# A change to a kernel

A Trainium2 kernel in raw Bass. Each change is traced through the code before it is run; then its result is given, and at the end why.

## The inputs

The reference program's inputs, by name, type and shape:

~~~text
x: float32 [32, 64, 128]
ctx_1024: float32 [32, 1601, 128]
mask_BxS2_bf1: bool [32, 1601]
L0_xattn_self_out_w: float32 [128, 128]
L0_xattn_self_out_b: float32 [128]
L0_xattn_cross_in_w: float32 [384, 128]
L0_xattn_cross_in_b: float32 [384]
L0_xattn_cross_out_w: float32 [128, 128]
L0_xattn_cross_out_b: float32 [128]
L0_xattn_ln1_g: float32 [128]
L0_xattn_ln1_b: float32 [128]
L0_xattn_ln2_g: float32 [128]
L0_xattn_ln2_b: float32 [128]
L0_xattn_ln3_g: float32 [128]
L0_xattn_ln3_b: float32 [128]
L0_xattn_ffn_w1: float32 [512, 128]
L0_xattn_ffn_b1: float32 [512]
L0_xattn_ffn_w2: float32 [128, 512]
L0_xattn_ffn_b2: float32 [128]
L0_attn_Wq: float32 [128, 128]
L0_attn_Wk: float32 [128, 128]
L0_attn_Wv: float32 [128, 128]
L0_attn_Wo: float32 [128, 128]
L0_attn_fmq_w: float32 [16, 16]
L0_attn_fmq_b: float32 [16]
L0_attn_fmk_w: float32 [16, 16]
L0_attn_fmk_b: float32 [16]
L0_attn_rms_w: float32 [16]
L0_ffn_Wr: float32 [128, 8]
L0_ffn_br: float32 [8]
L0_ffn_W1: float32 [8, 128, 192]
L0_ffn_b1: float32 [8, 192]
L0_ffn_W2: float32 [8, 192, 128]
L0_ffn_b2: float32 [8, 128]
L1_xattn_Wq: float32 [1024, 128]
L1_xattn_Wkv: float32 [2048, 128]
L1_xattn_Wout: float32 [128, 1024]
L1_xattn_b_out: float32 [128]
L1_attn_wq: float32 [128, 128]
L1_attn_bq: float32 [128]
L1_attn_wk: float32 [128, 128]
L1_attn_bk: float32 [128]
L1_attn_wv: float32 [128, 128]
L1_attn_bv: float32 [128]
L1_attn_wg: float32 [128, 128]
L1_attn_bg: float32 [128]
L1_attn_wo: float32 [128, 128]
L1_attn_bo: float32 [128]
L1_attn_wd: float32 [16, 128]
L1_attn_bd: float32 [16]
L1_attn_gamma: float32 [128]
L1_attn_beta: float32 [128]
L1_ffn_Wr: float32 [128, 8]
L1_ffn_br: float32 [8]
L1_ffn_W1: float32 [8, 128, 512]
L1_ffn_b1: float32 [8, 512]
L1_ffn_W2: float32 [8, 128, 512]
L1_ffn_b2: float32 [8, 512]
L1_ffn_W3: float32 [8, 512, 128]
L1_ffn_b3: float32 [8, 128]
~~~

## The kernel

This version passes the check below. Parts that the changes do not touch are left out, as marked.

~~~python
from contextlib import ExitStack
import numpy as np
import concourse.bass as bass
from concourse import mybir
P = 128
B, L, D = 32, 64, 128
S = 1601
PAIRS = B // 2
G = 4
GROUPS = PAIRS // G
H = 16
HD = D // H
# ... lines 13 to 15 left out
XD = 64
# ... lines 17 to 19 left out
E = 8
F0 = 512
F1 = 192
F2 = 512
U1 = E * F1 // P
FT = F2 // P
# ... lines 26 to 29 left out
GONE = -1.0e30
# ... lines 31 to 39 left out
AX = mybir.AxisListType.X
STAGES = 8
def layout(items):
    at, n = {}, 0
    for name, w in items:
        at[name] = (n, w)
# ... lines 46 to 56 left out
R_AT, R_N = layout(R_ITEMS)
# ... lines 58 to 108 left out
    t["dist"] = np.clip(np.arange(L)[None] - (p % L)[:, None], 0, None)
    return np.concatenate([np.asarray(t[n], np.float32).reshape(P, w) for n, w in C_ITEMS], 1)
# ... lines 111 to 117 stand in the diff
        c = Shared()
        c.nc, c.A, c.out = nc, A, out
        c.sem = lambda name: ctx.enter_context(nc.semaphore(name))
        sb = lambda name, shape, dt=F32: ctx.enter_context(nc.sbuf_tensor(name, shape, dt))
        c.ps = ctx.enter_context(nc.psum_tensor("banks", [P, 8, 512], F32))
# ... lines 123 to 127 left out
        c.xT = sb("xT", [P, PAIRS + 1, D])
# ... lines 129 to 131 left out
        c.one = sb("one", [P, 1])
# ... lines 133 to 137 left out
        c.ARENA = 33000
        c.arena = sb("arena", [P, c.ARENA])
        def W(name, a=0, b=None):
            s, n = W_AT[name]
            return c.w[:, s + a:s + (n if b is None else b)]
# ... lines 143 to 145 left out
        def C(name, a=0, b=None):
            s, n = C_AT[name]
            return c.c[:, s + a:s + (n if b is None else b)]
        c.W, c.R, c.C = W, R, C
# ... lines 150 to 157 stand in the diff
            sems = []
            def new_sem(name):
# ... lines 160 to 162 left out
            run_segment(c, [part(c) for part in segment], last=left == 0 or n == len(segments) - 1)
            nc.clear_and_free_semaphores(sems)
            nc.all_engine_barrier()
            if left == 0:
                break
def run_segment(c, parts, last):
# ... lines 169 to 175 stand in the diff
                fn = m.engines.get(kind)
                if fn is None:
                    continue
                for s, v in m.before:
# ... lines 180 to 182 left out
        def _(sp):
            run("sp", sp)
            if last:
                for s, v in before:
                    sp.wait_ge(s, v)
                sp.dma_start(c.out.rearrange("(i b) l d -> (b l) i d", b=2), c.x[:]).then_inc(c.stored, 16)
                sp.wait_ge(c.stored, 16)
        @block.tensor
        def _(pe):
            run("pe", pe)
        @block.vector
        def _(dve):
            run("dve", dve)
        @block.scalar
        def _(act):
            run("act", act)
        @block.gpsimd
        def _(pool):
            run("pool", pool)
class Carver:
    def __init__(self, c):
        self.c, self.at = c, 0
    def f32(self, *shape):
        n = int(np.prod(shape))
        v = self.c.arena[:, self.at:self.at + n]
        self.at += n
        assert self.at <= self.c.ARENA, self.at
        if len(shape) > 1:
            names = "abcdef"[:len(shape)]
            v = v.rearrange(f"p ({' '.join(names)}) -> p {' '.join(names)}", **dict(zip(names[1:], shape[1:])))
        return v
    def bf16(self, *shape):
        return self.two_bytes(BF16, *shape)
    def f16(self, *shape):
        return self.two_bytes(F16, *shape)
# ... lines 218 to 228 left out
def spread(ap, n, axis=2):
    if axis == 2:
        return ap.unsqueeze(2).to_broadcast([P, ap.shape[1], n])
    return ap.unsqueeze(1).to_broadcast([P, n, ap.shape[1]])
def setup(c):
    A = c.A
    m = Stage()
    constant = c.sem("constants_set")
    def sp(eng):
        eng.dma_start(c.w[:], A["weights"]).then_inc(c.loaded, 16)
        eng.dma_start(c.r[:], A["rows"]).then_inc(c.loaded, 16)
        eng.dma_start(c.c[:], A["consts"]).then_inc(c.loaded, 16)
        eng.dma_start(c.x[:], A["x"].rearrange("(i b) l d -> (b l) i d", b=2)).then_inc(c.loaded, 16)
# ... lines 242 to 247 left out
    m.engines = dict(sp=sp, pool=pool)
    m.after = [(c.loaded, 64), (constant, 5)]
# ... lines 250 to 257 left out
class Norm:
    def __init__(self, c, k, name, affine=None):
        self.c, self.affine = c, affine
        self.stats = k.f32(G, 6)
        self.mv = k.f32(G, 2)
        self.rstd = k.f32(G, 1)
        self.s_stats, self.s_mv, self.s_rstd = (c.sem(f"{name}_{n}") for n in ("stats", "mean_var", "rstd"))
        self.log = k.f32(G)
        self.s_log = c.sem(f"{name}_log")
        self.ready = c.sem(f"{name}_ready")
        if affine:
            self.s_n, self.s_g = c.sem(f"{name}_normed"), c.sem(f"{name}_scaled")
    def dve(self, eng, g, src, dst, wait=None):
# ... lines 271 to 278 left out
        last = self.s_n if self.affine else self.ready
# ... lines 280 to 296 left out
class Norms:
    def __init__(self, c, k, name):
        self.c = c
        self.stats, self.mv = k.f32(PAIRS, 6), k.f32(PAIRS, 2)
        self.var, self.rstd = k.f32(PAIRS), k.f32(PAIRS)
        self.s_stats, self.s_mv, self.s_var, self.s_rstd, self.ready = (
            c.sem(f"{name}_{n}") for n in ("stats", "mean_var", "var", "rstd", "normed"))
# ... lines 304 to 326 left out
class Turn:
    def __init__(self, c, name):
        self.c = c
        self.ps, self.ready = c.sem(f"{name}_psum"), c.sem(f"{name}_ready")
# ... lines 331 to 338 left out
class HeadMix:
    def __init__(self, c, k, name):
        self.c = c
        self.spread = k.f32(G, 2, H * L)
        self.pt = k.f32(G, 2 * 512)
        self.vals = k.f32(G, 2 * D)
        n = lambda s: c.sem(f"{name}_{s}")
        self.s_spread, self.s_vps, self.s_vals, self.s_scores = n("keys_spread"), n("values_psum"), n("values"), n("scores")
        self.s_ptps, self.s_pt, self.s_o = n("probs_turned_psum"), n("probs_turned"), n("heads_psum")
# ... lines 348 to 411 left out
def self_attention(c):
    m = Stage()
    k = Carver(c)
    N = PAIRS
    scale = D ** -0.5
# ... lines 417 to 523 left out
    def act(eng):
        def spread_keys(g):
            eng.wait_ge(s["xT"], g + 1)
            for h in range(4):
                eng.activation(keys[:, g * G:(g + 1) * G, :, h, :].rearrange("p i b q -> p (i b) q"),
                               grp(c.xT, g).rearrange("p (x q) -> p x q", q=L), ACT.Copy,
                               scale=c.C("head4")[:, h:h + 1]).then_inc(s["keys"], 1)
# ... lines 531 to 539 left out
        def all_exps(i):
# ... lines 541 to 543 left out
            eng.activation(all_e[:, i % 3, :].rearrange("p (x n) -> p x n", x=2), c.ps[:, bank:bank + 2, :], ACT.Exp,
                           scale=scale).then_inc(s["all_exps"], 1)
# ... lines 546 to 591 left out
    def dve(eng):
# ... lines 593 to 595 left out
        def held(i, h):
            bank = 2 * (i % 2)
            return c.ps[:, bank + h // 8, h % 8 * L:(h % 8 + 1) * L]
        def top(i):
            eng.wait_ge(s["all_exps"], i + 1)
            wait_if(eng, s["marked"], i - 1)
            for h in range(H):
                last = eng.max(m8[:, i % 2, h, :], held(i, h))
# ... lines 604 to 606 left out
        def mark(i):
# ... lines 608 to 610 left out
            for h in range(H):
                last = eng.match_replace(rest_e[:, i % 2, h * L:(h + 1) * L], m8[:, i % 2, h, :], held(i, h), GONE)
# ... lines 613 to 646 left out
    m.engines = dict(pe=pe, dve=dve, act=act, pool=pool)
    m.after = [(s["yT"], GROUPS)]
    return m
def cross_attention_0(c):
    m = Stage()
    scale = HD ** -0.5
# ... lines 653 to 660 left out
    qf, qt = k.f32(4, L), k.f32(4, L)
# ... lines 662 to 665 left out
    lt, unit = k.bf16(2, P), k.bf16(P)
    om, s1, rd = k.f32(4, L), k.f32(L), k.f32(L)
    sem = lambda n: c.sem(f"x0_{n}")
# ... lines 669 to 679 left out
    o_ps, o_masked, s1_made, f_ps, f_rec, f_out = (sem(f"o_{n}") for n in (
        "psum", "masked", "summed", "final_psum", "recip", "out"))
    chunks = [(0, 512), (512, 1024), (1024, 1536), (1536, S)]
    UNITS = 4
    flat = lambda a: a.rearrange("p s q -> p (s q)")
    def later(i, v, by):
        return i + (v + by) // UNITS, (v + by) % UNITS
    def unit_no(i, v):
        return i * UNITS + v
# ... lines 689 to 691 left out
    def sp(eng):
        def load_ctx(i, b):
            bb, made = i * 2 + b, i * 8 + 4 * b - 4
            wait_if(eng, v_ps, made)
            eng.dma_start(ctxT[:, b, :], c.A["ctxT"][bass.ds(bb, 1), :, :].rearrange("o d s -> (o d) s"))\
               .then_inc(ctx_loaded[b], 16)
        def spread_keys(i, b, sh):
            if sh == 0:
                eng.wait_ge(k_split, i * 8 + 4 * b + 4)
            wait_if(eng, st_ps, i * 28 + 14 * b + 7 * sh - 21)
            eng.wait_ge(k4_preset[b], 1)
            for s in (2 * sh, 2 * sh + 1):
                for t, src in ((0, kh), (1, kl), (2, kh)):
                    for rt in range(2):
                        to, at = L * rt + 2 * HD * t, L * rt + 2 * HD * s
                        eng.dma_start(k4[to:to + 2 * HD, b, s, 0:S], src[at:at + 2 * HD, 0:S])\
                           .then_inc(k4_loaded[b][sh], 16)
        load_ctx(0, 0)
        load_ctx(0, 1)
        spread_keys(0, 0, 0)
        spread_keys(0, 0, 1)
        def body(i, more):
            if more:
                load_ctx(i + 1, 0)
            spread_keys(i, 1, 0)
            spread_keys(i, 1, 1)
            if more:
                load_ctx(i + 1, 1)
                spread_keys(i + 1, 0, 0)
                spread_keys(i + 1, 0, 1)
        pairs(eng, body)
# ... lines 723 to 738 left out
            eng.tensor_tensor(flat(qt), flat(qhi), c.C("low").to_broadcast([P, 4 * L]), ALU.mult).then_inc(q_low, 1)
# ... lines 740 to 756 left out
    def pe(eng):
        held = {}
        def take_bank7(until):
            if held["until"] is not None:
                eng.wait_ge(*held["until"])
            held["until"] = until
        def keys(i, b, n):
# ... lines 764 to 767 left out
            eng.matmul(c.ps[:, 7, 0:z - a], c.W("c_wk"), ctxT[:, b, a:z], start=True, stop=True).then_inc(k_ps, 1)
        def values(i, b, n):
            take_bank7((v_made, i * 8 + 4 * b + n + 1))
            for kt in range(4 * n, min(4 * n + 4, KT)):
                w = P if kt < KT - 1 else KL
                mm = eng.matmul(c.ps[0:w, 7, (kt % 4) * P:(kt % 4 + 1) * P], ctxT[:, b, kt * P:kt * P + w],
                                c.W("c_wv"), start=True, stop=True)
            mm.then_inc(v_ps, 1)
# ... lines 776 to 782 stand in the diff
            take_bank7((q4b_made, unit_no(i, v) + 1))
            eng.wait_ge(l_made, unit_no(i, v) + 1)
            for s2 in range(2):
                o = c.ps[:, 7, s2 * P:(s2 + 1) * P]
# ... lines 787 to 797 stand in the diff
                eng.matmul(c.ps[r, 7, at:at + L], c.C(a), s1, start=True, stop=False)
                mm = eng.matmul(c.ps[r, 7, at:at + L], c.C(b), om[:, 3, :], start=False, stop=True)
            mm.then_inc(f_ps, 1)
        def maxima(i, v, a):
            b, sh = v // 2, v % 2
            n = unit_no(i, v)
            if a == 0:
                eng.wait_ge(k4_loaded[b][sh], i * NDMA + NDMA)
                eng.wait_ge(q_spread, i * 4 + 2 * b + 2)
            for rt in range(2):
                wait_if(eng, a_max, n * 14 + 2 * a + rt - 1)
                h = slice(rt * L, rt * L + L)
                if a < 6:
                    s, x = 2 * sh + a // 3, a % 3
                    mm = eng.matmul(c.ps[:, rt, :], q4a[h, b, s, :], k4[h, b, s, x * 512:(x + 1) * 512],
                                    start=True, stop=True)
                else:
                    for s2 in range(2):
                        mm = eng.matmul(c.ps[:, rt, s2 * KL:(s2 + 1) * KL], q4a[h, b, 2 * sh + s2, :],
                                        k4[h, b, 2 * sh + s2, 1536:S], start=True, stop=True)
                mm.then_inc(a_ps, 1)
# ... lines 819 to 867 left out
        maxima(0, 1, 0)
        maxima(0, 1, 1)
        scores(0, 0, 0)
        scores(0, 0, 1)
        def body(i, more):
# ... lines 873 to 904 stand in the diff
        pairs(eng, body)
        final(PAIRS - 1, UNITS - 1)
    def dve(eng):
# ... lines 908 to 914 stand in the diff
            for rt in range(2):
                eng.wait_ge(a_ps, n * 14 + 2 * a + rt + 1)
                if a < 6:
                    o = mxp[:, v % 2, a // 3, rt, a % 3:a % 3 + 1]
                    s = c.ps[:, rt, :]
                else:
                    o = mxp[:, v % 2, :, rt, 3]
                    s = c.ps[:, rt, 0:2 * KL].rearrange("p (s n) -> p s n", n=KL)
                eng.tensor_reduce(o, s, AX, ALU.max).then_inc(a_max, 1)
        def spread_max(i, v):
            n = unit_no(i, v)
            eng.wait_ge(a_max, n * 14 + 14)
            eng.tensor_reduce(mx, mxp[:, v % 2].rearrange("p s r x -> p (s r) x"), AX, ALU.max).then_inc(mx_made, 1)
# ... lines 928 to 930 left out
            eng.tensor_tensor(mxs[:, :, 1], mx, mxs[:, :, 0], ALU.subtract).then_inc(mx_low, 1)
# ... lines 932 to 934 left out
            eng.tensor_tensor(o, c.C("shift").rearrange("p (h d) -> p h d", h=2).unsqueeze(1).to_broadcast([P, 4, 2, HD]),
                              mxs.unsqueeze(3).to_broadcast([P, 4, 2, HD]), ALU.mult).then_inc(l_made, 1)
# ... lines 937 to 943 left out
            eng.tensor_tensor(om[:].rearrange("p h q -> p (h q)"), c.ps[:, 6, 0:4 * L], c.C("diag"),
                              ALU.mult).then_inc(o_masked, 1)
            eng.wait_ge(o_masked, n + 1)
            eng.tensor_reduce(s1, om[:, 0:3, :].rearrange("p h q -> p q h"), AX, ALU.add).then_inc(s1_made, 1)
        def final(i, v):
            n = unit_no(i, v)
            b, r = v // 2, slice(v % 2 * L, v % 2 * L + L)
            eng.wait_ge(f_ps, n + 1)
            eng.reciprocal(rd[r, :], c.ps[r, 7, L:2 * L]).then_inc(f_rec, 1)
            eng.wait_ge(f_rec, n + 1)
            eng.tensor_tensor(c.o[r, i, b * L:(b + 1) * L], c.ps[r, 7, 0:L], rd[r, :], ALU.mult).then_inc(f_out, 1)
        eng.tensor_copy(unit, c.C("ident")).then_inc(unit_made, 1)
        eng.memset(lt.rearrange("p s n -> p (s n)"), 0.0).then_inc(l_zero, 1)
        for b in range(2):
            eng.tensor_copy(k4[:, b].rearrange("p s n -> p (s n)"), c.C("ones").to_broadcast([P, 4 * (S + 1)]))\
# ... lines 959 to 967 left out
        def body(i, more):
            for v in range(UNITS):
                here = lambda by: more or v + by < UNITS
                old = i + v > 0
                for st in range(STEPS):
                    if st == 0 and old:
                        mask_mix(*later(i, v, -1))
                    if st < 5:
                        if here(1):
# ... lines 977 to 991 stand in the diff
    def act(eng):
        def keys(i, b, n):
# ... lines 994 to 996 left out
            eng.activation(kf[:, a:z], c.ps[:, 7, 0:z - a], ACT.Identity, bias=c.W("c_bk")).then_inc(k_copied, 1)
        def values(i, b, n):
# ... lines 999 to 1004 left out
            eng.activation(o, s, ACT.Copy).then_inc(v_made, 1)
        def exps(i, v, st):
# ... lines 1007 to 1010 left out
            eng.activation(pr[0:w, at % 4, :].rearrange("p (x n) -> p x n", x=2)[:, :, 0:n], c.ps[0:w, bank:bank + 2, 0:n],
                           ACT.Exp, scale=scale).then_inc(p_made, 1)
# ... lines 1013 to 1018 left out
        def body(i, more):
            for v in range(UNITS):
# ... lines 1021 to 1028 stand in the diff
                        elif more:
                            keys(i + 1, v // 2, n)
        pairs(eng, body)
    m.engines = dict(sp=sp, pool=pool, pe=pe, dve=dve, act=act)
    m.after = [(f_out, PAIRS * UNITS)]
# ... lines 1034 to 1165 left out
    m.engines = dict(pe=pe, dve=dve, act=act, pool=pool)
    m.after = [(s["x_ready"], GROUPS)]
    return m
def linear_attention(c):
    m = Stage()
    k = Carver(c)
    N = PAIRS
# ... lines 1173 to 1180 left out
    at = k.f32(2, 4, G * 2 * L)
# ... lines 1182 to 1258 left out
    def act(eng):
# ... lines 1260 to 1269 left out
        for g in range(GROUPS):
            eng.wait_ge(s["q_psum"], g + 1)
            for f in range(2):
                for h in range(2):
                    eng.activation(qs[:, g, f, :, h, :], cols(c.ps[:, 5, :]), ACT.Exp, scale=1.0 - 2.0 * f,
                                   bias=off[:, f, h:h + 1]).then_inc(s["q_made"], 1)
# ... lines 1276 to 1279 left out
        eng.activation(lg, ss, ACT.Ln, scale=1.0 / LD, bias=c.eps[:, 0:1]).then_inc(s["logs"], 1)
        eng.wait_ge(s["logs"], 1)
        eng.activation(rr, lg, ACT.Exp, scale=-0.5).then_inc(s["rstd"], 1)
# ... lines 1283 to 1287 left out
    def dve(eng):
        one = lambda n: c.W(n).to_broadcast([P, 2])
# ... lines 1290 to 1304 left out
        def squares(g):
# ... lines 1306 to 1311 left out
            eng.tensor_reduce(ss[:, g * G * LH:(g + 1) * G * LH], by_head(sq), AX, ALU.add).then_inc(s["sums"], 1)
# ... lines 1313 to 1319 left out
        for g in range(GROUPS):
            o = grp(on, g)
            eng.tensor_tensor(by_head(o), by_head(o), spread(rr[:, g * G * LH:(g + 1) * G * LH], LD), ALU.mult)\
               .then_inc(s["scaled"], 1)
            eng.wait_ge(s["scaled"], g + 1)
            o = o.rearrange("p (i d) -> p i d", d=D)
            eng.tensor_tensor(o, o, c.R("rms").unsqueeze(1).to_broadcast([P, G, D]), ALU.mult).then_inc(s["weighted"], 1)
# ... lines 1327 to 1329 left out
    m.engines = dict(pe=pe, dve=dve, act=act, pool=pool)
    m.after = [(s["x_ready"], GROUPS)]
    return m
def mixture(c, layer):
    m = Stage()
    nm = f"m{layer}"
# ... lines 1336 to 1346 stand in the diff
    xn = k.f32(N, D)
    stats, mv, var, rstd = k.f32(N, 6), k.f32(N, 2), k.f32(N), k.f32(N)
    lg, ex, sm, rs = k.f32(N, E), k.f32(N, E), k.f32(N), k.f32(N)
    NS = 6
    pr, rest, m8 = k.f32(N, E + NS), k.f32(N, E + NS), k.f32(N, 8)
    comb, combT = k.f32(N, E), k.f32(P)
    NH = 4
    hT = k.f32(NH, G * P)
    gate = k.f32(2, G * P) if layer == 2 else None
# ... lines 1356 to 1358 left out
    s = {n: c.sem(f"{nm}_{n}") for n in names}
    if layer == 1:
# ... lines 1361 to 1363 left out
    A = c.A
    last_use = {u: e for e in range(E) for u, _ in need(e)}
# ... lines 1366 to 1377 stand in the diff
                eng.wait_ge(s["normed"], i + 1)
                mm = eng.transpose(c.ps[:, g, j * P:(j + 1) * P], xn[:, i, :], c.C("ident"))
# ... lines 1380 to 1386 left out
        eng.wait_ge(s["w_loaded"], 16 * nw)
        def hidden(g, u):
            n = g * units + u
            w = slice(u * P, (u + 1) * P)
            wait_if(eng, s["hidden"], n - 1)
            if layer == 1:
# ... lines 1393 to 1400 stand in the diff
            eng.wait_ge(s["hidden"], g * units + need(e)[-1][0] + 1)
            for j in range(G):
                for x, (u, wo) in enumerate(need(e)):
                    mm = eng.matmul(c.ps[:, 4 + e % 2, j * P:(j + 1) * P], hT[:, (g * units + u) % NH, j * P:(j + 1) * P],
                                    w3[:, wo * D:(wo + 1) * D], start=x == 0, stop=x == len(need(e)) - 1)
            mm.then_inc(s["out_psum"], 1)
# ... lines 1407 to 1412 stand in the diff
                eng.wait_ge(s["bias_added"], g)
            r = slice(g * G * E, (g + 1) * G * E)
            eng.matmul(c.ps[:, 6, :], combT[r, :], bo[r, :], start=True, stop=True).then_inc(s["bias_psum"], 1)
# ... lines 1416 to 1450 left out
    def free_hidden(eng, n):
        v = n - NH
        if v >= 0:
            eng.wait_ge(s["out_psum"], v // units * E + last_use[v % units] + 1)
    def act(eng):
# ... lines 1456 to 1461 stand in the diff
            eng.wait_ge(s["combT_psum"], 1)
            eng.activation(combT, c.ps[:, 7, 0:P], ACT.Copy).then_inc(s["combT"], 1)
        def fold(f):
# ... lines 1465 to 1467 left out
            eng.activation(dst[:, 4 * t:4 * t + 4, :].rearrange("p (x h) d -> p h x d", h=2),
                           c.ps[:, 2:4, 0:2 * D].rearrange("p h (x d) -> p h x d", x=2), ACT.Copy).then_inc(q["folded"], 1)
        def turn_queries(g):
            eng.wait_ge(q["turned_psum"], g + 1)
            eng.activation(xT(g), c.ps[:, 2 + g % 2, :], ACT.Copy).then_inc(q["xT"], 1)
        folds = {(need(e)[-1][0] + 3): e for e in range(E)}
        for n in range(GROUPS * units):
# ... lines 1475 to 1477 left out
            if layer == 1 and n >= units and n % units == units - 1 and n // units > 0:
                turn_queries(n // units - 1)
            if n == need(1)[-1][0] + 2:
                weights()
            eng.wait_ge(s["hidden_psum"], n + 1)
            if layer == 1:
                free_hidden(eng, n)
# ... lines 1485 to 1501 stand in the diff
            eng.bn_stats(stats[:, i, :], c.x[:, i, :]).then_inc(s["stats"], 1)
        for i in range(N):
# ... lines 1504 to 1513 stand in the diff
        eng.wait_ge(s["biased"], 1)
        if layer == 2:
            eng.tensor_copy(pr[:, :, 0:E], lg).then_inc(s["probs"], 1)
        eng.tensor_reduce(sm, lg, AX, ALU.max).then_inc(s["max"], 1)
        eng.wait_ge(s["max"], 1)
        eng.tensor_tensor(lg, lg, spread(sm, E), ALU.subtract).then_inc(s["shifted"], 1)
        eng.wait_ge(s["exps"], 1)
        if layer == 1:
            eng.tensor_reduce(rs, ex, AX, ALU.add).then_inc(s["sums"], 1)
            eng.wait_ge(s["sums"], 1)
            eng.reciprocal(sm, rs).then_inc(s["recips"], 1)
            eng.wait_ge(s["recips"], 1)
            eng.tensor_tensor(pr[:, :, 0:E], ex, spread(sm, E), ALU.mult).then_inc(s["probs"], 1)
# ... lines 1527 to 1529 left out
        for i in range(N):
            last = eng.max(m8[:, i, :], pr[:, i, :])
        last.then_inc(s["top8"], 1)
        eng.wait_ge(s["top8"], 1)
        settle(c, eng)
        for i in range(N):
            last = eng.match_replace(rest[:, i, :], m8[:, i, :], pr[:, i, :], GONE)
        last.then_inc(s["marked"], 1)
        eng.wait_ge(s["marked"], 1)
        if layer == 1:
            eng.scalar_tensor_tensor(out=comb, in0=rest[:, :, 0:E], scalar=GONE / 2, in1=pr[:, :, 0:E], op0=ALU.is_le,
                                     op1=ALU.mult).then_inc(s["comb"], 1)
        else:
            eng.scalar_tensor_tensor(out=ex, in0=rest[:, :, 0:E], scalar=GONE / 2, in1=ex, op0=ALU.is_le,
                                     op1=ALU.mult).then_inc(s["chosen"], 1)
            eng.wait_ge(s["chosen"], 1)
            eng.tensor_reduce(rs, ex, AX, ALU.add).then_inc(s["sums"], 1)
            eng.wait_ge(s["sums"], 1)
# ... lines 1548 to 1553 stand in the diff
            eng.wait_ge(s["out_psum"], n + 1)
            wait_if(eng, s["out_added"], n)
            if e == 2:
                eng.wait_ge(s["bias_added"], g + 1)
# ... lines 1558 to 1564 stand in the diff
                eng.wait_ge(s["bias_psum"], g + 1)
                eng.wait_ge(s["out_added"], n + 1)
                x = c.x[:, g * G:(g + 1) * G, :].rearrange("p i d -> p (i d)")
                eng.tensor_tensor(x, c.ps[:, 6, :], x, ALU.add).then_inc(s["bias_added"], 1)
        def measure(g):
            eng.wait_ge(s["out_added"], g * E + E)
            q_norms.dve_measure(eng, g, lambda i: c.x[:, i, :])
        for g in range(GROUPS):
            for e in range(E):
                if layer == 2:
                    for f in range(FT):
                        n = g * units + e * FT + f
                        if f == 2 and n > 2:
                            results((n - FT) // units, e - 1 if e else E - 1)
# ... lines 1579 to 1585 stand in the diff
                    if g > 0 and e == 2:
                        measure(g - 1)
# ... lines 1588 to 1590 left out
        if layer == 1:
            measure(GROUPS - 1)
            q_norms.dve_apply(eng, GROUPS - 1, lambda i: c.x[:, i, :], lambda i: xn[:, i, :])
# ... lines 1594 to 1599 stand in the diff
    return mixture(c, 1)
def cross_attention_1(c):
    m = Stage()
    scale = XD ** -0.5
# ... lines 1604 to 1609 left out
    qf = c.y[:].rearrange("p (b i) d -> p b (i d)", b=2)
# ... lines 1611 to 1617 left out
    peak, per_peak, unit = k.f32(1), k.f32(1), k.f32(2, 1)
    ones, diag, row = k.f32(P), k.f32(P), k.f32(P)
# ... lines 1620 to 1625 left out
    sem = lambda n: c.sem(f"x1_{n}")
# ... lines 1627 to 1630 left out
    peaked, floored, inverse, units, diag_made = (sem(n) for n in ("ctx_peak", "peak_floored", "peak_inverse", "ctx_unit",
# ... lines 1632 to 1640 left out
    f_ps, out_made = sem("out_psum"), sem("out_made")
# ... lines 1642 to 1647 left out
    def sp(eng):
        n = (KT - 1) * P
        eng.wait_ge(padded, 1)
        for bt in range(B):
            b = bt % 2
            if bt > 0:
                eng.wait_ge(ctx_split, bt)
                eng.wait_ge(peaked, bt)
            eng.dma_start(ctxT, c.A["ctxT"][bt]).then_inc(ctxT_loaded, 16)
            wait_if(eng, hidden, bt - 1)
            eng.dma_start(mrow8[:, b, 0:S], c.A["mask"][bt:bt + 1, :].to_broadcast([P, S])).then_inc(mask_loaded[b], 16)
            wait_if(eng, n_split, bt)
            eng.dma_start(ctxn[:, 0:KT - 1, :], c.A["ctx"][bt, 0:n, :].rearrange("(t p) d -> p t d", p=P)).then_inc(ctx_loaded, 16)
            eng.dma_start(ctxn[0:KL, KT - 1, :], c.A["ctx"][bt, n:S, :]).then_inc(ctx_loaded, 16)
    def pool(eng):
        one = lambda *n: (c.one[:] if len(n) == 1 else c.one[:].unsqueeze(2)).to_broadcast([P, *n])
# ... lines 1664 to 1687 left out
    def pe(eng):
# ... lines 1689 to 1731 left out
        def queries(i, x):
            take_bank6((q_made, i * 4 + x + 1))
            for h in range(4):
                mm = eng.matmul(c.ps[:, 6, h * P:(h + 1) * P], c.fold[:, 4 * x + h, :], c.xT[:, i, :], start=True, stop=True)
            mm.then_inc(q_ps, 1)
# ... lines 1737 to 1749 left out
        def final(bt):
            b = bt % 2
            take_bank6((out_made, bt + 1))
            mm = eng.matmul(c.ps[b * L:(b + 1) * L, 6, 0:D], c.C("stack"), acc[:, b, :], start=True, stop=True)
            mm.then_inc(f_ps, 1)
# ... lines 1755 to 1785 left out
        p, at = g // 2, g % 2 * P
# ... lines 1787 to 1793 left out
    def dve(eng):
        def low(g, gr):
# ... lines 1796 to 1799 left out
        def maxima(g, half):
            a, z = halves[half]
            eng.wait_ge(scored[half], g + 1)
            if half == 0:
                wait_if(eng, t_ps, 4 * (g - 3))
                if g % T == 0:
                    eng.wait_ge(hidden, g // T + 1)
            src = c.ps[:, 2 * half:2 * half + 2, :].rearrange("p x n -> p (x n)")[:, 0:z - a]
            settle(c, eng)
            eng.tensor_tensor_reduce(out=sm[:, g % 4, a:z], in0=src, in1=hide[:, g // T % 2, a:z], scale=1.0,
                                     scalar=-BIG, op0=ALU.add, op1=ALU.max,
                                     accum_out=mx[:, g % 4, half:half + 1]).then_inc(taken[half], 1)
            if half == 1:
                eng.wait_ge(taken[0], g + 1)
                eng.wait_ge(taken[1], g + 1)
                eng.tensor_scalar(nmx[:, g % 4, :], mx[:, g % 4, 0:1], mx[:, g % 4, 1:2], -scale, ALU.max,
                                  ALU.mult).then_inc(shift, 1)
        def peaks(bt):
# ... lines 1818 to 1828 left out
            eng.tensor_scalar(diag, c.C("ident"), per_peak, TOP, ALU.mult, ALU.mult).then_inc(diag_made, 1)
        def project(t):
# ... lines 1831 to 1837 left out
            if hp == 0:
                eng.wait_ge(bias_ready, 1)
                wait_if(eng, f_ps, bt - 1)
                before = first_acc
            else:
                eng.wait_ge(y_added, t)
                before = acc[:, b, :]
            eng.scalar_tensor_tensor(out=acc[:, b, :], in0=c.ps[:, 6, t % 2 * P:t % 2 * P + D], scalar=r, in1=before, op0=ALU.mult,
                                     op1=ALU.add).then_inc(y_added, 1)
        def final(bt):
            b = bt % 2
            x = c.x[b * L:(b + 1) * L, bt // 2, :]
            eng.wait_ge(f_ps, bt + 1)
            eng.tensor_tensor(x, c.ps[b * L:(b + 1) * L, 6, 0:D], x, ALU.add).then_inc(out_made, 1)
# ... lines 1852 to 1876 left out
    def act(eng):
        def high(g, gr):
# ... lines 1879 to 1893 left out
        def queries(i, x):
            eng.wait_ge(q_ps, i * 4 + x + 1)
            wait_if(eng, q_split, i * 2)
            o = qf.rearrange("p b (h q) -> p h b q", q=L)[:, 4 * x:4 * x + 4]
            eng.activation(o, c.ps[:, 6, :].rearrange("p (h b q) -> p h b q", b=2, q=L), ACT.Copy).then_inc(q_made, 1)
# ... lines 1899 to 1907 left out
        for g in range(TILES + LATE):
# ... lines 1909 to 1918 left out
            if g < TILES:
                high(g, 2)
                high(g, 3)
            if g + AHEAD < TILES:
                exp(g + AHEAD)
    m.engines = dict(sp=sp, pool=pool, pe=pe, dve=dve, act=act)
    m.after = [(out_made, B)]
    return m
# ... lines 1927 to 1932 stand in the diff
    norms = Norms(c, k, "ra_pre")
# ... lines 1934 to 1954 left out
    at, _ = R_AT["a_bg"]
# ... lines 1956 to 2098 left out
    def act(eng):
# ... lines 2100 to 2103 left out
        def spread_keys(g):
            eng.wait_ge(s["rotated"], g + 1)
            for h in range(4):
                eng.activation(keys[:, g * G:(g + 1) * G, :, h, :].rearrange("p i b q -> p (i b) q"),
                               kT[:, g % 2, :].rearrange("p (x q) -> p x q", q=L), ACT.Copy,
                               scale=c.C("head4")[:, h:h + 1]).then_inc(s["keys"], 1)
# ... lines 2110 to 2132 left out
        eng.activation(flat, flat, ACT.Identity, bias=c.one[:, 0:1]).then_inc(s["decay_e1"], 1)
# ... lines 2134 to 2136 left out
        eng.activation(flat, flat, ACT.Exp, scale=-8.0 * LN2, bias=c.dec[:, 0:1]).then_inc(s["decay_x"], 1)
        eng.wait_ge(s["decay_x"], 1)
        eng.activation(flat, flat, ACT.Ln, scale=-1.0, bias=c.one[:, 0:1]).then_inc(s["decay"], 1)
# ... lines 2140 to 2182 left out
    def dve(eng):
# ... lines 2184 to 2228 left out
        def centre(g):
            eng.wait_ge(s["mu_psum"], g + 1)
            o = by_head(grp(on, g))
            eng.tensor_tensor(o, o, spread(c.ps[:, 7, 0:G * H], HD), ALU.subtract).then_inc(s["centred"], 1)
# ... lines 2233 to 2236 left out
            eng.tensor_reduce(rs[:, 1, :], by_head(sq), AX, ALU.add).then_inc(s["sqsum"], 1)
        def scale(g):
# ... lines 2239 to 2241 left out
            eng.tensor_tensor(by_head(o), by_head(o), spread(rstd, HD), ALU.mult).then_inc(s["normed"], 1)
# ... lines 2243 to 2247 left out
            eng.wait_ge(s["gate"], g + 1)
            eng.tensor_tensor(o, o, grp(gate, g), ALU.mult).then_inc(s["gated"], 1)
# ... lines 2250 to 2252 left out
        for t in range(LAST + 1):
            if 2 <= t < N + 2:
# ... lines 2255 to 2260 stand in the diff
                if t == 4 * g + 7:
                    centre(g)
                if t == 4 * g + 9:
# ... lines 2264 to 2271 stand in the diff
_INS = ["x", "ctxT", "ctx", "mask", "weights", "rows", "consts", "m1w1", "m1w2", "m1bo", "m2w1", "m2w2", "m2w3", "m2bo", "xw"]
def kernel(**inputs):
# ... lines 2274 to 2313 left out
    w = dict(self_out=v["L0_xattn_self_out_w"].T, c_wq=wq, c_wk=ciw[D + kq].T, c_wv=ciw[2 * D:].T,
# ... lines 2315 to 2319 left out
             m2_b2=rows_of(v["L1_ffn_b2"].reshape(-1, 1)),
             a_wq=v["L1_attn_wq"], a_wqT=v["L1_attn_wq"].T, a_wk=v["L1_attn_wk"], a_wkT=v["L1_attn_wk"].T,
             a_wv=v["L1_attn_wv"].T, a_wg=v["L1_attn_wg"].T, a_wo=v["L1_attn_wo"].T, a_wd=v["L1_attn_wd"].T,
             c_bq=bq, c_bk=col(cib[D + kq]), c_bv=col(cib[2 * D:]), ffn_b1=rows_of(v["L0_xattn_ffn_b1"].reshape(-1, 1)),
# ... lines 2324 to 2333 left out
    a = dict(
# ... lines 2335 to 2341 left out
        m2w1=v["L1_ffn_W1"].transpose(1, 0, 2).reshape(P, E * F2), m2w2=v["L1_ffn_W2"].transpose(1, 0, 2).reshape(P, E * F2),
        m2w3=rows_of(v["L1_ffn_W3"].reshape(E * F2, D)),
# ... lines 2344 to 2356 left out
~~~

## The check

Each version is built for the chip and then run in the instruction-level simulator with its race detector on. The run must end, and the outputs must be finite and agree with the reference within bounds. A version can fail by a data race, a semaphore race, a deadlock, NaN or inf, wrong values, a read of memory that it has not written, or a refusal by the build. The simulator fills memory that was never written with NaN and refuses most reads of bytes that still belong to an earlier tile. The race detector takes semaphore waits and drains, with what follows from them, as order. Queue order serves between TensorE's matmuls and transposes, except in the row-tile case below; on another engine it does not order a compute instruction's write after an earlier compute instruction's read, whatever the distance. It also counts as data races, when nothing orders them, two engines on one PSUM bank and 32-partition quadrant, reads included; two matmuls from different row tiles of one tiling mode into one bank and quadrant; and two Pool instructions in which different Q7 cores both read or both write the same 16 partitions, the cores being counted from each operand's start partition. A wait on an engine's compute instruction covers its earlier compute instructions. Most reads of SBUF or PSUM bytes last written under another tensor's name are refused, padding included.

## Change 1, to the kernel above

~~~diff
--- before.py
+++ after.py
@@ -111,7 +111,7 @@
 class Shared:
     pass
 class Stage:
-    pass
+    beside = False
 def build(nc, A, out, stages=STAGES):
     ctx = ExitStack()
     with ctx:
@@ -150,8 +150,8 @@
         c.loaded = ctx.enter_context(nc.semaphore("inputs_loaded"))
         c.stored = ctx.enter_context(nc.semaphore("output_stored"))
         segments = [[setup, self_attention, cross_attention_0, feed_forward, linear_attention],
-                    [mixture_0], [cross_attention_1], [rotary_attention, mixture_1]]
-        left = stages + 1
+                    [mixture_0], [cross_attention_1], [rotary_attention, weights_2, mixture_1]]
+        left = stages + 2
         for n, segment in enumerate(segments):
             segment = segment[:left]
             left -= len(segment)
@@ -169,7 +169,10 @@
     nc = c.nc
     before = []
     for m in parts:
-        m.before, before = before, m.after
+        if m.beside:
+            m.before, before = [], before + m.after
+        else:
+            m.before, before = before, m.after
     with nc.Block() as block:
         def run(kind, eng):
             for m in parts:
@@ -776,7 +779,7 @@
         def queries(i, b):
             take_bank7((q_made, i * 2 + b + 1))
             for s in range(4):
-                mm = eng.matmul(c.ps[:, 7, 2 * P + s * L:2 * P + (s + 1) * L], c.W("c_wq", s * P, (s + 1) * P),
+                mm = eng.matmul(c.ps[:, 7, s * L:(s + 1) * L], c.W("c_wq", s * P, (s + 1) * P),
                                 c.xT[:, i, b * L:(b + 1) * L], start=True, stop=True)
             mm.then_inc(q_ps, 1)
         def shifts(i, v):
@@ -787,11 +790,8 @@
                 eng.matmul(o, lt[:, s2, :], unit, start=True, stop=False)
                 mm = eng.matmul(o, unit, q4a[:, v // 2, 2 * (v % 2) + s2, :], start=False, stop=True)
             mm.then_inc(m_ps, 1)
-        def final(i, v, alone=True):
-            if alone:
-                take_bank7((f_out, unit_no(i, v) + 1))
-            else:
-                held["until"] = (f_out, unit_no(i, v) + 1)
+        def final(i, v):
+            take_bank7((f_out, unit_no(i, v) + 1))
             eng.wait_ge(s1_made, unit_no(i, v) + 1)
             r = slice(v % 2 * L, v % 2 * L + L)
             for at, a, b in ((0, "num_a", "num_b"), (L, "den_a", "den_b")):
@@ -873,32 +873,29 @@
             for v in range(UNITS):
                 b = v // 2
                 here = lambda by: more or v + by < UNITS
-                asks = v % 2 == 1 and more
                 for st in range(STEPS):
                     if st < 5:
                         if here(1):
                             maxima(*later(i, v, 1), st + 2)
-                    elif st == 5 and here(2):
-                        maxima(*later(i, v, 2), 0)
-                    if st == 2:
-                        if asks:
-                            queries(i + 1, v // 2)
-                        if i + v > 0:
-                            final(*later(i, v, -1), alone=not asks)
-                    elif st < 5:
-                        n = st - (st > 2)
+                    elif here(2):
+                        maxima(*later(i, v, 2), st - 5)
+                    if st < 4:
+                        n = st
                         if v % 2 == 0:
                             if here(2):
                                 values(*((i, 1) if v == 0 else (i + 1, 0)), n)
                         elif more:
                             keys(i + 1, v // 2, n)
+                    elif st == 4:
+                        if i + v > 0:
+                            final(*later(i, v, -1))
+                    elif st == 6 and v % 2 == 1 and more:
+                        queries(i + 1, v // 2)
                     mix(i, v, st)
                     if st < 5:
                         scores(i, v, st + 2)
                     if st == 5 and here(1):
                         shifts(*later(i, v, 1))
-                    if st == 6 and here(2):
-                        maxima(*later(i, v, 2), 1)
                 if here(1):
                     scores(*later(i, v, 1), 0)
                     scores(*later(i, v, 1), 1)
@@ -908,7 +905,7 @@
         def queries(i, b):
             eng.wait_ge(q_ps, i * 2 + b + 1)
             wait_if(eng, q_spread, i * 4 + 2 * b)
-            eng.tensor_tensor(qf, c.ps[:, 7, 2 * P:2 * P + 4 * L].rearrange("p (s q) -> p s q", q=L), spread(c.W("c_bq"), L),
+            eng.tensor_tensor(qf, c.ps[:, 7, 0:4 * L].rearrange("p (s q) -> p s q", q=L), spread(c.W("c_bq"), L),
                               ALU.add).then_inc(q_made, 1)
         def maxima(i, v, a):
             n = unit_no(i, v)
@@ -977,15 +974,14 @@
                             maxima(*later(i, v, 1), st + 2)
                     elif here(2):
                         maxima(*later(i, v, 2), st - 5)
-                    if st == 2 and v % 2 == 1 and more:
-                        eng.wait_ge(f_ps, unit_no(i, v))
-                        queries(i + 1, v // 2)
-                    if st == 2 and old:
-                        final(*later(i, v, -1))
                     if st == 4 and here(1):
                         spread_max(*later(i, v, 1))
+                    if st == 4 and old:
+                        final(*later(i, v, -1))
                     if st == 5 and here(1):
                         add_shift(*later(i, v, 1))
+                    if st == 6 and v % 2 == 1 and more:
+                        queries(i + 1, v // 2)
         pairs(eng, body)
         mask_mix(PAIRS - 1, UNITS - 1)
         final(PAIRS - 1, UNITS - 1)
@@ -1021,8 +1017,8 @@
                 here = lambda by: more or v + by < UNITS
                 for st in range(STEPS):
                     exps(i, v, st)
-                    if st in (1, 2, 4, 5):
-                        n = st - 1 - (st > 3)
+                    if 1 <= st < 5:
+                        n = st - 1
                         if v % 2 == 0:
                             if here(2):
                                 values(*((i, 1) if v == 0 else (i + 1, 0)), n)
@@ -1336,11 +1332,20 @@
     k = Carver(c)
     N = PAIRS
     if layer == 1:
-        w1, w2, w3 = k.f32(E * F1), None, k.f32(2 * E * D)
+        w1, w3 = k.f32(E * F1), k.f32(2 * E * D)
         units, bias, router, row = U1, "m1_b1", "r1", "br1"
         need = lambda e: [(3 * e // 2, 2 * e), (3 * e // 2 + 1, 2 * e + 1)]
     else:
-        w1, w2, w3 = k.f32(E * F2), k.f32(E * F2), k.f32(E * FT * D)
+        w12 = c.w12
+        wh, wl, w3 = k.f16(2, E, F2), k.f16(2, E, F2), k.f32(E * FT * D)
+        xh, xl = k.f16(N * D), k.f16(N * D)
+        ones, diag, top, peak_col = k.f32(P), k.f32(2 * E), k.f32(1), k.f32(1)
+        peak, per_peak, unit, per_unit = (k.f32(2, E) for _ in range(4))
+        b2, comb2 = k.f32(E, FT), k.f32(N, E)
+        t = {n: c.sem(f"{nm}_{n}") for n in ("ones", "peaks_turned", "peak", "floored", "peak_diag", "peak_psum", "peak_spread",
+                                             "per_peak", "scale", "unit", "per_unit", "b2", "scaled", "high", "split", "x_high",
+                                             "x_low", "comb2")}
+        XTOP, WTOP = 1024.0, 16384.0
         units, bias, router, row = E * FT, "m2_b1", "r2", "br2"
         need = lambda e: [(e * FT + f, e * FT + f) for f in range(FT)]
     bo = k.f32(G * D)
@@ -1366,12 +1371,18 @@
     xT = lambda g: c.xT[:, g * G:(g + 1) * G, :].rearrange("p i d -> p (i d)")
     def sp(eng):
         for w, name in (((w1, "m1w1"), (w3, "m1w2"), (bo, "m1bo")) if layer == 1 else
-                        ((w1, "m2w1"), (w2, "m2w2"), (w3, "m2w3"), (bo, "m2bo"))):
+                        ((w3, "m2w3"), (bo, "m2bo"))):
             eng.dma_start(w, A[name]).then_inc(s["w_loaded"], 16)
         if layer == 1:
             eng.dma_start(xw.rearrange("p a n -> p (a n)"), A["xw"]).then_inc(q["w_loaded"], 16)
-    nw = 3 if layer == 1 else 4
+    nw = 3 if layer == 1 else 2
     def pe(eng):
+        if layer == 2:
+            eng.wait_ge(w12.peaked, 2 * E)
+            eng.transpose(c.ps[0:2 * E, 7, 0:P], w12.peaks, c.C("ident")).then_inc(t["peaks_turned"], 1)
+            eng.wait_ge(t["ones"], 1)
+            eng.wait_ge(t["peak_diag"], 1)
+            eng.matmul(c.ps[:, 7, P:P + 2 * E], ones[0:2 * E, :], diag[0:2 * E, :], start=True, stop=True).then_inc(t["peak_psum"], 1)
         for g in range(GROUPS):
             for j in range(G):
                 i = g * G + j
@@ -1393,8 +1404,19 @@
                 eng.matmul(c.ps[:, n % 2, :], w1[:, w], xT(g), start=True, stop=True).then_inc(s["hidden_psum"], 1)
             else:
                 bk = 2 * (n % 2)
-                eng.matmul(c.ps[:, bk, :], w1[:, w], xT(g), start=True, stop=True)
-                eng.matmul(c.ps[:, bk + 1, :], w2[:, w], xT(g), start=True, stop=True).then_inc(s["hidden_psum"], 1)
+                e, f = u // FT, slice(u % FT * P, (u % FT + 1) * P)
+                at = slice(g * G * P, (g + 1) * G * P)
+                if u == 0:
+                    eng.wait_ge(t["x_high"], g + 1)
+                    eng.wait_ge(t["x_low"], g + 1)
+                if g == 0 and u % FT == 0:
+                    eng.wait_ge(t["split"], e + 1)
+                for x in range(2):
+                    o = c.ps[:, bk + x, :]
+                    eng.matmul(o, wh[:, x, e, f], xh[:, at], start=True, stop=False)
+                    eng.matmul(o, wh[:, x, e, f], xl[:, at], start=False, stop=False)
+                    mm = eng.matmul(o, wl[:, x, e, f], xh[:, at], start=False, stop=True)
+                mm.then_inc(s["hidden_psum"], 1)
         def results(g, e):
             n = g * E + e
             wait_if(eng, s["out_added"], n - 1)
@@ -1407,6 +1429,8 @@
         def biases(g):
             if g == 0:
                 eng.wait_ge(s["comb"], 1)
+                if layer == 2:
+                    eng.wait_ge(t["peak_spread"], 1)
                 eng.transpose(c.ps[:, 7, 0:P], comb.rearrange("p i e -> p (i e)"), c.C("ident")).then_inc(s["combT_psum"], 1)
                 eng.wait_ge(s["combT"], 1)
             else:
@@ -1456,6 +1480,9 @@
         for g in range(GROUPS):
             eng.wait_ge(s["turned_psum"], g + 1)
             eng.activation(xT(g), c.ps[:, g, :], ACT.Copy).then_inc(s["xT"], 1)
+        if layer == 2:
+            for g in range(GROUPS):
+                eng.activation(xh[:, g * G * P:(g + 1) * G * P], c.ps[:, g, :], ACT.Copy, scale=XTOP).then_inc(t["x_high"], 1)
         eng.wait_ge(s["shifted"], 1)
         eng.activation(ex.rearrange("p i e -> p (i e)"), lg.rearrange("p i e -> p (i e)"), ACT.Exp).then_inc(s["exps"], 1)
         def weights():
@@ -1485,17 +1512,31 @@
                 eng.activation(hT[:, n % NH, :], c.ps[:, n % 2, :], ACT.Gelu, bias=c.W(bias, u, u + 1)).then_inc(s["hidden"], 1)
             else:
                 wait_if(eng, s["hidden"], n - 1)
-                eng.activation(gate[:, n % 2, :], c.ps[:, 2 * (n % 2), :], ACT.Silu,
-                               bias=c.W(bias, u, u + 1)).then_inc(s["gate"], 1)
+                if n == 0:
+                    eng.wait_ge(t["unit"], 1)
+                eng.activation(gate[:, n % 2, :], c.ps[:, 2 * (n % 2), :], ACT.Silu, bias=c.W(bias, u, u + 1),
+                               scale=unit[:, 0, u // FT:u // FT + 1]).then_inc(s["gate"], 1)
         if layer == 1:
             turn_queries(GROUPS - 1)
     def pool(eng):
+        if layer == 2:
+            eng.memset(ones, 1.0).then_inc(t["ones"], 1)
         eng.wait_ge(s["mean_var"], N)
         eng.tensor_tensor(var, mv[:, :, 1], c.eps[:].to_broadcast([P, N]), ALU.add).then_inc(s["var"], 1)
         eng.wait_ge(s["var"], 1)
         eng.tensor_tensor(rstd, var, c.power[:].to_broadcast([P, N]), ALU.pow).then_inc(s["rstd"], 1)
         if layer == 1:
             q_norms.pool(eng)
+        else:
+            one = c.one[:].unsqueeze(2).to_broadcast([P, 2, F2])
+            eng.wait_ge(t["scale"], 1)
+            for e in range(E):
+                w = w12.raw[:, :, e, :]
+                eng.tensor_tensor(w, w, spread(per_peak[:, :, e], F2), ALU.mult).then_inc(t["scaled"], 1)
+                eng.wait_ge(t["scaled"], e + 1)
+                eng.tensor_tensor(wh[:, :, e, :], w, one, ALU.mult).then_inc(t["high"], 1)
+                eng.wait_ge(t["high"], e + 1)
+                eng.tensor_tensor(wl[:, :, e, :], w, wh[:, :, e, :], ALU.subtract).then_inc(t["split"], 1)
     def dve(eng):
         eng.memset(pr[:, :, E:E + NS], BIG).then_inc(s["sentinels"], 1)
         for i in range(N):
@@ -1504,10 +1545,32 @@
             eng.wait_ge(s["stats"], i + 1)
             settle(c, eng)
             eng.bn_aggr(mv[:, i, :], stats[:, i, :]).then_inc(s["mean_var"], 1)
+        if layer == 2:
+            eng.wait_ge(t["peaks_turned"], 1)
+            eng.tensor_reduce(top[0:2 * E, :], c.ps[0:2 * E, 7, 0:P], AX, ALU.max).then_inc(t["peak"], 1)
+            eng.wait_ge(t["peak"], 1)
+            eng.tensor_scalar(peak_col[0:2 * E, :], top[0:2 * E, :], 1e-25, None, ALU.max).then_inc(t["floored"], 1)
+            eng.wait_ge(t["floored"], 1)
+            eng.tensor_scalar(diag[0:2 * E, :], c.C("ident")[0:2 * E, 0:2 * E], peak_col[0:2 * E, :], None,
+                              ALU.mult).then_inc(t["peak_diag"], 1)
         eng.wait_ge(s["rstd"], 1)
         for i in range(N):
             eng.tensor_scalar(xn[:, i, :], c.x[:, i, :], mv[:, i, 0:1], rstd[:, i:i + 1], ALU.subtract,
                               ALU.mult).then_inc(s["normed"], 1)
+            if layer == 2 and i == 0:
+                eng.wait_ge(t["peak_psum"], 1)
+                eng.tensor_copy(peak, c.ps[:, 7, P:P + 2 * E].rearrange("p (w e) -> p w e", w=2)).then_inc(t["peak_spread"], 1)
+                eng.wait_ge(t["peak_spread"], 1)
+                eng.reciprocal(per_unit, peak).then_inc(t["per_peak"], 1)
+                eng.wait_ge(t["per_peak"], 1)
+                eng.tensor_scalar(per_peak, per_unit, WTOP, None, ALU.mult).then_inc(t["scale"], 1)
+                eng.tensor_scalar(unit, peak, 1 / (WTOP * XTOP), None, ALU.mult).then_inc(t["unit"], 1)
+        if layer == 2:
+            for g in range(GROUPS):
+                eng.wait_ge(t["x_high"], g + 1)
+                at = slice(g * G * P, (g + 1) * G * P)
+                eng.scalar_tensor_tensor(out=xl[:, at], in0=c.ps[:, g, :], scalar=XTOP, in1=xh[:, at], op0=ALU.mult,
+                                         op1=ALU.subtract).then_inc(t["x_low"], 1)
         eng.wait_ge(s["logits"], 1)
         eng.tensor_tensor(lg, c.ps[:, 6, 0:N * E].rearrange("p (i e) -> p i e", e=E),
                           c.R(row).unsqueeze(1).to_broadcast([P, N, E]), ALU.add).then_inc(s["biased"], 1)
@@ -1548,6 +1611,14 @@
             eng.reciprocal(sm, rs).then_inc(s["recips"], 1)
             eng.wait_ge(s["recips"], 1)
             eng.tensor_tensor(comb, ex, spread(sm, E), ALU.mult).then_inc(s["comb"], 1)
+            eng.wait_ge(s["comb"], 1)
+            eng.wait_ge(t["unit"], 1)
+            eng.tensor_tensor(comb2, comb, unit[:, 1, :].unsqueeze(1).to_broadcast([P, N, E]), ALU.mult).then_inc(t["comb2"], 1)
+            eng.wait_ge(t["scale"], 1)
+            eng.scalar_tensor_tensor(out=b2, in0=c.W("m2_b2").rearrange("p (e f) -> p e f", e=E), scalar=XTOP,
+                                     in1=spread(per_peak[:, 1, :], FT), op0=ALU.mult, op1=ALU.mult).then_inc(t["b2"], 1)
+            eng.wait_ge(t["b2"], 1)
+            eng.wait_ge(t["comb2"], 1)
         eng.wait_ge(s["comb"], 1)
         def results(g, e):
             n = g * E + e
@@ -1558,7 +1629,7 @@
             for j in range(G):
                 i = g * G + j
                 x = c.x[:, i, :]
-                last = eng.scalar_tensor_tensor(out=x, in0=c.ps[:, 4 + e % 2, j * P:(j + 1) * P], scalar=comb[:, i, e:e + 1],
+                last = eng.scalar_tensor_tensor(out=x, in0=c.ps[:, 4 + e % 2, j * P:(j + 1) * P], scalar=(comb if layer == 1 else comb2)[:, i, e:e + 1],
                                                 in1=x, op0=ALU.mult, op1=ALU.add)
             last.then_inc(s["out_added"], 1)
             if e == 1:
@@ -1579,7 +1650,7 @@
                         eng.wait_ge(s["gate"], n + 1)
                         free_hidden(eng, n)
                         eng.scalar_tensor_tensor(out=hT[:, n % NH, :], in0=c.ps[:, 2 * (n % 2) + 1, :],
-                                                 scalar=c.W("m2_b2", n % units, n % units + 1), in1=gate[:, n % 2, :],
+                                                 scalar=b2[:, e, f:f + 1], in1=gate[:, n % 2, :],
                                                  op0=ALU.add, op1=ALU.mult).then_inc(s["hidden"], 1)
                 else:
                     results(g, e)
@@ -1594,6 +1665,8 @@
         if layer == 2:
             results(GROUPS - 1, E - 1)
     m.engines = dict(sp=sp, pe=pe, dve=dve, act=act, pool=pool)
+    if layer == 2:
+        assert k.at <= w12.low
     m.after = [(s["out_added"], GROUPS * E), (s["bias_added"], GROUPS)] + ([(q["xT"], GROUPS)] if layer == 1 else [])
     return m
 def mixture_0(c):
@@ -1927,6 +2000,7 @@
 def rotary_attention(c):
     m = Stage()
     k = Carver(c)
+    c.w12 = Weights2(c)
     N = PAIRS
     xn, qT, gate, on = c.fold, c.foldv, c.y, c.o
     wqr, wkr, br = k.f32(D), k.f32(D), k.f32(2)
@@ -2255,6 +2329,7 @@
                 divide(t - 2)
             if t < N:
                 shift(t)
+                c.w12.dve_peak(eng, t)
             for g in range(GROUPS):
                 if t == 4 * g + 5:
                     sums(g)
@@ -2264,8 +2339,30 @@
                     scale(g)
                 if t == 4 * g + 14:
                     add(g)
+    assert k.at <= c.w12.low
     m.engines = dict(pe=pe, dve=dve, act=act, pool=pool)
     m.after = [(s["x_ready"], GROUPS)]
+    return m
+class Weights2:
+    def __init__(self, c):
+        top = c.ARENA - 2 * E * F2
+        self.low = top - 2 * E
+        self.raw = c.arena[:, top:].rearrange("p (w e f) -> p w e f", w=2, e=E)
+        self.peaks = c.arena[:, self.low:top]
+        self.loaded, self.peaked = c.sem("w12_loaded"), c.sem("w12_peaks")
+    def dve_peak(self, eng, n):
+        w, e = n // E, n % E
+        eng.wait_ge(self.loaded, 32)
+        eng.tensor_reduce(self.peaks[:, n:n + 1], self.raw[:, w, e, :], AX, ALU.max,
+                          apply_absolute_value=True).then_inc(self.peaked, 1)
+def weights_2(c):
+    m = Stage()
+    m.beside = True
+    def sp(eng):
+        for w, name in ((0, "m2w1"), (1, "m2w2")):
+            eng.dma_start(c.w12.raw[:, w].rearrange("p e f -> p (e f)"), c.A[name]).then_inc(c.w12.loaded, 16)
+    m.engines = dict(sp=sp)
+    m.after = []
     return m
 def mixture_1(c):
     return mixture(c, 2)
~~~

### Trace

1. The diff, in order.
- `Stage.beside`, `left = stages + 2` and `run_segment`: a part may start without waits.
- Cross attention 0, PE/DVE/ACT: bank 7 columns of `queries`, and the step at which `final`, `queries`, `keys` and `values` run.
- `mixture` layer 2 buffers: `w1`/`w2` become f16 `wh`/`wl`; `xh`, `xl`, `ones`, `diag`, `peak`, `unit`, `b2`, `comb2` and 18 semaphores are new.
- `sp`: two loads, `nw = 2`.
- `pe`: peak transpose and matmul in bank 7, then six matmuls per hidden unit into banks `bk` and `bk + 1`.
- `act`: second read of banks 0 to 3 into `xh`; Silu with scale `unit`.
- `pool`: `ones`, then scaling and splitting of the weights.
- `dve`: peak chain, `xl` from banks 0 to 3, `comb2`, `b2`.
- `Weights2`, `weights_2`: raw weights at the arena top, peaks taken during rotary attention.

2. Segments. The parts number 5+1+1+3 = 10, and `left = 8 + 2` = 10. For `weights_2`, `m.before` is [] and `before` stays rotary's list plus an empty one, so `mixture_1` still waits for rotary. The barrier `nc.all_engine_barrier()` precedes the early DMA. This closes.

3. Arena. `top` = 33000 − 8192 = 24808 and `low` = 24792. Layer 2 takes 4096+4096+4096 for `wh`, `wl`, `w3`, then 1024+1024, then 128+16+1+1+64+32+128, which makes 14706. `bo` gives 15218, `xn` 17266, statistics 17426, logits 17714, top-8 buffers 18290, `comb`/`combT` 18546, `hT` 20594 and `gate` 21618. The limit is 24792, a margin of 3174 words, with lines 1356 to 1358 not printed. Rotary's own extent is guarded by `assert k.at <= c.w12.low`; its total cannot be formed here.

4. Early weights. Two DMAs increment `w12_loaded` by 16 each, and `dve_peak` waits for 32, the full count. The Trainium skill says only full counts prove landing, and 32 is the full count of both. `if t < N` gives n = 0..15, hence `w` 0..1 and `e` 0..7, and `peaked` reaches 16 = `2 * E`. Does Pool overwrite `raw` while DVE still reads it? Pool waits on `t["scale"]`, a later DVE instruction, so the peak reads are covered.

5. Cross attention 0. For v = 1, bank 7 is used by keys at st 0..3, final at st 4, shifts at st 5 and queries at st 6. Each calls `take_bank7`, which waits for the previous reader. DVE takes final at st 4, add_shift at st 5 and queries at st 6, the same order; ACT evacuates keys at st 1..4. `queries(i + 1, 0)` comes at v = 1, st 6, while its first user `maxima(i+1, 0, 0)` is at v = 2, st 5. `queries(i + 1, 1)` comes at v = 3, st 6, while `maxima(i+1, 2, 0)` is at v = 0, st 5 of the next trip. DVE's `final` waits on `f_ps` before the next `mask_mix` rewrites `om`. No cycle appears in the printed lines.

6. Peak chain. PE waits for `peaked` 16 and transposes [128,16] to `ps[0:16, 7, 0:128]`. DVE waits, reduces, floors at 1e-25 and builds `diag` [16,16]. PE waits on `peak_diag`, a DVE instruction after the bank read, then writes columns 128..143 of bank 7. DVE copies them after `peak_psum`. `ones` is set by Pool's first instruction, so nothing in this chain waits in a circle. The later transpose into bank 7 waits on `peak_spread`. Closed.

7. Values. `xh` is at most about 11.3·1024 = 11.6k and the scaled weights at most 16384, both inside f16. Hidden sums carry XTOP·WTOP/peak; the gate is multiplied by `unit[:, 0]`; `b2` carries XTOP·`per_peak`, and `comb2` removes it through `unit[:, 1]`. The algebra agrees. `per_peak`, `unit` and `b2` are all waited for before their users.

8. Pool. `spread(per_peak[:, :, e], F2)` is [P,2,512], matching `raw[:, :, e, :]`. The waits `scaled`, `high` and `split` at e+1 order each step. All operands are in SBUF, as required, since GpSimd cannot touch PSUM.

9. Banks 0 to 3. The transposes put group g in bank g. ACT reads bank g once for `xT`, then again for `xh` (`x_high` g+1). DVE reads bank g once more: `eng.wait_ge(t["x_high"], g + 1)`, then `in0=c.ps[:, g, :]`, incrementing `x_low` to g+1. So bank 1 is free only at `x_low` = 2, bank 2 at 3 and bank 3 at 4. What does PE await before it overwrites them?

10. `hidden(0, 0)`: n = 0, bk = 0, and the loop `for x in range(2)` writes banks 0 and 1. Printed waits are `x_high` ≥ 1, `x_low` ≥ 1 and `split` ≥ 1; `wait_if` on `hidden` with n − 1 = −1 demands nothing. These free bank 0 only. DVE's second `xl` instruction reads bank 1 and is unordered with the matmul at x = 1, as is ACT's second `xh` read.

11. Does some other wait cover it? `split` 1 is Pool's and depends on `scale`, issued by DVE after i = 0 of the normalisation, long before the `xl` loop. `w_loaded` is a DMA count. The router part (lines 1380 to 1386) is left out; its unchanged lines cannot wait on the new `t` semaphores, and an `xT` wait covers ACT's first reads only, which precede every `xh` read. A wait on `comb` would cover everything, as `comb` follows the `xl` loop on DVE, but it sits in `biases(0)`. The calling lines are left out. ACT calls `weights()`, which waits on `combT_psum`, only at n = 7 + 2 = 9, after evacuating units 0 to 8, so `biases(0)` most likely follows the first hidden units.

12. `hidden(0, 1)`: n = 1, bk = 2, writing banks 2 and 3. `u == 0` is false, `u % FT == 0` is false, and `hidden` ≥ 0 demands nothing. Banks 2 and 3 are overwritten with no proof that `x_low` reached 3 or 4. From n = 2 on, `hidden` ≥ 1 holds: DVE writes `hT` after the whole `xl` loop, so middle and last trips are ordered. The fault is confined to n = 0 and n = 1.

13. Consequence. The Trainium skill (PSUM page) says a TensorE write against a ScalarE or VectorE access on one bank and quadrant is a collision, and it must be guarded by semaphore. A late read would also take hidden sums for normalised inputs, but the missing order is itself reported first.

14. Weighing. The bank 7 rescheduling, the arena split and the scaling all close on the printed lines. The open place is banks 1 to 3 between the new `xl`/`xh` reads and the first two hidden units, where `x_low` ≥ 1 stands for a needed 2 and then 4. Only an unseen early wait could cover it, and ACT's order speaks against one. The forecast is a data race.

Verdict before the run: it fails with a data race (chance of passing: 12 in 100).

### Result

The version failed with a data race.

~~~text
PsumBankConflict: PSUM bank conflict (core 0): PE WRITE(banks) and the earlier Activation READ(banks) both use PSUM bank 1, partitions 0-31, and nothing orders them: the earlier instruction is Activation instruction #2536 and engine PE is only synchronized with Activation instructions through #2535.
Prior Instruction I-54357 : ACT Activation out=[dt.float16@arena_set+25088:[[66000, 128], [1, 512]]] in=[dt.float32@banks_set+512:[[4096, 128], [1, 512]], 0, 1024, 0] func=ActivationFunctionType.Copy  update:S[m2_x_high]++1
Current Instruction I-51525 :  PE Matmult out=[dt.float32@banks_set+512:[[4096, 128], [1, 512]]] in=[dt.float16@arena_set+24576:[[66000, 128], [1, 512]], dt.float16@arena_set+4096:[[66000, 128], [1, 128]]] start_tensor_calc=True stop_tensor_calc=False tile_size=(128, 128) tile_position=(0, 0) 
~~~

## Trying a fix

Step 10 found it: activation #2536 reads bank 1 (`banks_set+512`) into `xh` for g = 1 (`arena_set+25088`). The x = 1 matmul (weights at 4096) writes that bank, ordered only through #2535. Steps 9 and 12 extend it to banks 2 and 3; both counts must be `GROUPS`.

~~~diff
--- before.py
+++ after.py
@@ -1408,6 +1408,6 @@
                 at = slice(g * G * P, (g + 1) * G * P)
                 if u == 0:
-                    eng.wait_ge(t["x_high"], g + 1)
-                    eng.wait_ge(t["x_low"], g + 1)
+                    eng.wait_ge(t["x_high"], GROUPS)
+                    eng.wait_ge(t["x_low"], GROUPS)
                 if g == 0 and u % FT == 0:
                     eng.wait_ge(t["split"], e + 1)
~~~

Before its first hidden matmul PE now holds proof of all four `xh` reads on ACT and all four `xl` reads on DVE, so banks 0 to 3 are free. Both loops need only the transposes and the peak chain, which PE issues earlier, so no circle of waits appears. Both semaphores reach exactly 4, and no space is added. The remaining risk is a fault the early stop hid, in the two-byte split's accuracy or the later `comb2` and `b2` steps. Chance of passing: 88 in 100.

The patched version passed the check.

The run confirms the order on banks 0 to 3, though it was not run on a chip. This cures the fault. "Both counts must be `GROUPS`" is too strong: n = 0 needs 2 and n = 1 needs 4, so some overlap of n = 0 with the reads of banks 2 and 3 is given up. "Need only the transposes and the peak chain" is false: `eng.wait_ge(s["rstd"], 1)` also makes DVE wait for Pool.

## Why change 1 failed

The deciding rule comes from the check and the PSUM page of the Trainium skill: two engines on one bank and quadrant need an order between them, reads included. Before the change ACT's `xT` copies were the only printed reads of the transposes, and a PE wait on `xT` in the left-out lines likely ordered them.

On a chip nothing enforces the order either. The Trainium skill gives `PSUM_COLLISION`, with mostly wrong data for a colliding reader.

The trace in hindsight. The forecast was right, by the real cause. Step 10 decided it and holds. The arena count of step 3 holds as far as `xh`: its 12288 words before that buffer match the printed f16 offset 24576. Step 8 counts `split` among Pool's waits: Pool waits on `scaled` and `high` and only increments `split`, while the wait at e + 1 is PE's. The forecast did not rest on this.

Step 11 leaned on left-out lines and a "most likely" about `biases(0)`. The result settles that no wait before the reported matmul covers ACT's g = 1 read. The DVE reads of banks 1 to 3 and the `hidden(0, 1)` writes of step 12 are not in the message. The patched version leaves neither open, since PE waits for `x_low` and `x_high` at 4 before n = 0.

To carry over. When a change adds later reads of PSUM banks that another loop reuses, list every bank each early trip of that loop writes, and check that its waits reach the last reader of each of them, not just the reader with the same group number.
